# A change to a kernel

A Trainium2 kernel in raw Bass. Each change is traced through the code before it is run; then its result is given, and at the end why.

## The inputs

The reference program's inputs, by name, type and shape:

~~~text
x: float32 [16, 56, 256]
ctx_2048: float32 [16, 1500, 256]
L0_attn_w_qkv: float32 [768, 256]
L0_attn_w_out: float32 [256, 256]
L0_attn_w_c1: float32 [64, 256]
L0_attn_w_c2: float32 [1, 64]
L0_xattn_wq: float32 [256, 256]
L0_xattn_bq: float32 [256]
L0_xattn_wkv: float32 [512, 256]
L0_xattn_bkv: float32 [512]
L0_xattn_wp: float32 [256, 256]
L0_xattn_bp: float32 [256]
L0_ffn_gate_w: float32 [256, 8]
L0_ffn_gate_b: float32 [8]
L0_ffn_w1: float32 [8, 256, 1024]
L0_ffn_b1: float32 [8, 1024]
L0_ffn_w2: float32 [8, 1024, 256]
L0_ffn_b2: float32 [8, 256]
~~~

## The kernel

This version passes the check below. Parts that the changes do not touch are left out, as marked.

~~~python
from contextlib import ExitStack
import numpy as np
import concourse.bass as bass
from concourse import mybir
ALU = mybir.AluOpType
ACT = mybir.ActivationFunctionType
AX = mybir.AxisListType
F32 = mybir.dt.float32
F32R = mybir.dt.float32r
BF16 = mybir.dt.bfloat16
F16 = mybir.dt.float16
U32 = mybir.dt.uint32
I32 = mybir.dt.int32
B, S, D = 16, 56, 256
M = 1500
H, DH = 16, 16
E, F = 8, 1024
P = 128
CH = D // P
SP = 64
TILES = B * SP // P
HG = P // DH
# ... lines 23 to 25 left out
PAIRS = H // 2
QW = 2 * S
VW = DH + 1
CHUNKS, MC = 3, 500
MT = 125
# ... lines 31 to 40 stand in the diff
MASKED = -1e30
BANK_S = 0
BANK_T = 3
# ... lines 44 to 47 left out
BANK_A = 7
def decoder_layer(nc, x_tok, x_T, ctx_T, w_qkv_T, w_out_T, wq, bq_row, w_kv_T, bk_col, bv_row, wp, bp_row,
                  gate_w, gate_b_row, w1, b1, w2, b2, rope_cos, rope_sin, head_mask, pair_mask, causal, ident, iota_row, sel,
                  before, valid, dump, iota_tiles, out):
    with ExitStack() as ctx:
        def sb(name, shape, dt=F32):
            return ctx.enter_context(nc.sbuf_tensor(name, shape, dt))[:]
        def sem(name):
            return ctx.enter_context(nc.semaphore(name))
        ps = ctx.enter_context(nc.psum_tensor("ps", [P, 8, 512], F32))
# ... lines 58 to 60 left out
        iota8 = sb("iota8", [P, E])
# ... lines 62 to 66 left out
        before16 = sb("before16", [P, P], BF16)
        ones16 = sb("ones16", [P, P], BF16)
        valid_sb = sb("valid_sb", [P, 1])
        dump_sb = sb("dump_sb", [P, TILES, 2])
        iota_t = sb("iota_t", [P, GT])
        neg_half = sb("neg_half", [P, TILES])
        x1_all = sb("x1_all", [P, TILES, D])
        o_all = sb("o_all", [P, TILES, D])
        acc = x1_all
        comb = sb("comb", [P, 2, TILES])
# ... lines 77 to 97 stand in the diff
        wkv_lo = sb("wkv_lo", [P, CH, 2 * D], F32R)
# ... lines 99 to 137 stand in the diff
        a_st = sb("a_st", [P, 6])
        a_mv = sb("a_mv", [P, 2])
# ... lines 140 to 168 left out
        w_am = sm[:, 0:CH, 0:2]
        w_s = sm[:, CH:2 * CH, 0:2]
# ... lines 171 to 190 stand in the diff
        got = w1_sb.rearrange("p e c f -> p (e c f)").rearrange("p (k t n) -> p k t n", k=2, t=TILES)
        kv_in = sem("kv_in")
# ... lines 193 to 197 left out
        set_dve = sem("set_dve")
        set_pe = sem("set_pe")
        set_act = sem("set_act")
        set_pool = sem("set_pool")
        ctx_hi_done = sem("ctx_hi_done")
        ctx_lo_done = sem("ctx_lo_done")
        unit_done = sem("unit_done")
# ... lines 205 to 257 left out
        a_q1_done = sem("a_q1_done")
# ... lines 259 to 261 left out
        a_qlo_done = sem("a_qlo_done")
# ... lines 263 to 271 left out
        b_x2_kept = sem("b_x2_kept")
        b_tx2_done = sem("b_tx2_done")
        b_x2T_done = sem("b_x2T_done")
        b_gate_done = sem("b_gate_done")
        b_lg_done = sem("b_lg_done")
# ... lines 277 to 285 stand in the diff
        b1_in = sem("b1_in")
        b2_in = sem("b2_in")
        y_out = [sem(f"y_out{i}") for i in range(2)]
        tx_done = sem("tx_done")
# ... lines 290 to 299 left out
        f_var = sem("f_var")
        f_rstd = sem("f_rstd")
# ... lines 302 to 308 stand in the diff
        FOR_DEC = [(wqkv_sb[:], w_qkv_T), (cos_sb[:], rope_cos), (sin_sb[:], rope_sin), (id32[:], ident),
                   (hmask[:], head_mask), (pmask[:], pair_mask), (causal_sb[:], causal), (wout_sb[:], w_out_T)]
        SMALL = [(w_nat[0], wq), (w_nat[1], wp), (bq_b[:], bq_row), (bp_b[:], bp_row), (gw_sb[:], gate_w),
                 (gb_b[:], gate_b_row), (sel_sb[:], sel), (before32, before), (valid_sb[:], valid),
                 (dump_sb[:], dump), (iota_t[:], iota_tiles), (iota8[:], iota_row)]
        KEYS, VALUES = (0, 1), (2, 3)
        UNIT = ((0, 0), (0, 2), (0, 1), (0, 3), (1, 2), (1, 0), (2, 0), (1, 3), (1, 1), (2, 2), (2, 3), (2, 1))
        KEY_UNITS = [u for u in range(UNITS) if UNIT[u][1] in KEYS]
        C_FREE = (9 - UNITS, 0, 4)
        def key_place(par, c, g):
            return g if g == 1 else 2 * ((par + c) % 2)
        def key_turn(b, c, g):
            n = CHUNKS * b + c
            return n if g == 1 else n // 2
# ... lines 323 to 329 stand in the diff
        block = ctx.enter_context(nc.Block())
        at = {}
        @block.vector
        def _(dve):
            V = nc.vector
            def quantise(src, am, s, rs, t1, dst, own, n, rows):
                shape = [P, rows, D]
                V.tensor_reduce(am, src, AX.X, ALU.max, apply_absolute_value=True).then_inc(own, 1)
                dve.wait_ge(own, n + 1)
                V.tensor_scalar(s, am, 1.0 / 127.0, 1e-8, ALU.mult, ALU.max).then_inc(own, 1)
                dve.wait_ge(own, n + 2)
                V.reciprocal(rs, s).then_inc(own, 1)
                dve.wait_ge(own, n + 3)
                V.tensor_tensor(t1, src, rs.unsqueeze(2).to_broadcast(shape), ALU.mult).then_inc(own, 1)
                dve.wait_ge(own, n + 4)
                V.tensor_scalar(t1, t1, ROUND, ROUND - 127.0, ALU.add, ALU.max).then_inc(own, 1)
                dve.wait_ge(own, n + 5)
                V.tensor_scalar(dst, t1, ROUND + 127.0, ROUND, ALU.min, ALU.subtract).then_inc(own, 1)
            dve.wait_ge(kv_in, 16 * len(FOR_KV))
            V.tensor_copy(wkv_hi[:], wkv_raw).then_inc(set_dve, 1)
# ... lines 350 to 381 left out
            def o_step(b, par, t):
                rows = slice(SP * par, SP * par + S)
# ... lines 384 to 387 left out
                dst = o_all[rows, bass.ds(t, 1)].rearrange("p a (h d) -> p (a h) d", h=H)
# ... lines 389 to 392 left out
            def a_step(k, t):
# ... lines 394 to 415 left out
                elif k == 7:
                    dve.wait_ge(a_rs_done, t + 1)
                    dve.wait_ge(a_pv_done, t + 1)
                    for j in range(2):
                        rows = slice(SP * j, SP * j + SP)
                        src = ps[rows, BANK_A].rearrange("p (r j x) -> p r j x", r=PAIRS, j=2)[:, :, j]
# ... lines 422 to 459 left out
                elif k in (13, 14):
# ... lines 461 to 463 left out
                    V.tensor_tensor(low, ps[2 * PD:KS, BANK_A].rearrange("p (r n) -> p r n", r=4), low,
                                    ALU.subtract).then_inc(a_qlo_done, 1)
            def a_tail(k, t):
                if k == 4:
                    dve.wait_ge(a_masked, 2 * t + 2)
                    V.tensor_reduce(a_mx[:], a_s, AX.X, ALU.max).then_inc(a_max_done, 1)
                    dve.wait_ge(a_max_done, t + 1)
                    V.tensor_tensor(a_s, a_s, a_mx[:].unsqueeze(2).to_broadcast([P, H, SP]), ALU.subtract).then_inc(a_sub_done, 1)
            def kbd_part(j):
                dve.wait_ge(a_qkT_done, 1)
                for g in range(CH):
                    V.tensor_tensor(a_kbd[:, j, g], a_qkT[:, CH + g, SP * j:SP * j + SP].unsqueeze(1).to_broadcast([P, HG, SP]),
                                    hmask[:].unsqueeze(2).to_broadcast([P, HG, SP]), ALU.mult).then_inc(a_kbd_done, 1)
            def b_step(k, t):
                if k == 2:
                    dve.wait_ge(b_p_done, t + 1)
                    V.scalar_tensor_tensor(b_y, ps[:, BANK_A, 0:D], b_s[:], swp_b[:], ALU.mult, ALU.mult).then_inc(b_sum, 1)
                elif k == 5:
                    dve.wait_ge(b_gate_done, t + 1)
# ... lines 483 to 488 stand in the diff
                    o = o_all[:, bass.ds(t, 1)].rearrange("p a n -> p (a n)")
                    V.tensor_reduce(b_am[:], o, AX.X, ALU.max, apply_absolute_value=True).then_inc(b_grid, 1)
                    dve.wait_ge(b_grid, 5 * t + 1)
                    V.tensor_scalar(b_s[:], b_am[:], 1.0 / 127.0, 1e-8, ALU.mult, ALU.max).then_inc(b_grid, 1)
                    dve.wait_ge(b_grid, 5 * t + 2)
                    V.reciprocal(b_rs[:], b_s[:]).then_inc(b_grid, 1)
                    dve.wait_ge(b_grid, 5 * t + 3)
                    V.tensor_scalar(b_q, o, b_rs[:], ROUND, ALU.mult, ALU.add).then_inc(b_grid, 1)
                    dve.wait_ge(b_grid, 5 * t + 4)
                    V.tensor_scalar(b_q, b_q, ROUND - 127.0, ROUND + 127.0, ALU.max, ALU.min).then_inc(b_grid, 1)
                    dve.wait_ge(b_grid, 5 * t + 5)
                    V.tensor_scalar(b_oq[:], b_q, ROUND, None, ALU.subtract).then_inc(b_oq_done, 1)
                elif k == 2:
                    dve.wait_ge(b_sum, 3 * t + 1)
                    V.tensor_tensor(b_y, b_y, bp_b[:], ALU.add).then_inc(b_sum, 1)
                    dve.wait_ge(b_sum, 3 * t + 2)
                    V.tensor_tensor(b_y, b_y, x1_all[:, bass.ds(t, 1)].rearrange("p a n -> p (a n)"), ALU.add).then_inc(b_sum, 1)
# ... lines 506 to 547 left out
            for k in range(A_STEPS):
# ... lines 549 to 563 left out
                elif k == 7:
                    dve.wait_ge(set_dve, 18)
                    dve.wait_ge(set_act, 4)
# ... lines 567 to 573 stand in the diff
            batch(1, 1, 0, 1, True, None)
            for it in range(1, TILES - 1):
                batch(2 * it, 0, it, it + 1, True, it - 1)
                batch(2 * it + 1, 1, it, it + 1, True, it - 1)
# ... lines 578 to 584 stand in the diff
            def own(ins):
                ins.then_inc(p_dve, 1)
# ... lines 587 to 663 stand in the diff
            def y_step(g, par, n):
                e = dve.value_load(e_tab[0:1, bass.ds(g, 1)], min_val=0, max_val=E - 1)
                dve.wait_ge(m2_done, g + 1)
                if not (isinstance(n, int) and n == 0):
                    dve.wait_ge(y_out[par], 16 * n)
                V.tensor_tensor(y_sb[:, par], ps[:, Y_BANK + par, 0:D], b2_all[:, bass.ds(e, 1)].rearrange("p a n -> p (a n)"),
                                ALU.add).then_inc(y_ready, 1)
# ... lines 671 to 703 left out
        def _(sp):
            for dst, src in FOR_KV:
                sp.dma_start(dst, src[:]).then_inc(kv_in, 16)
            def load_x(t, first=False):
                if not first:
                    sp.wait_ge(a_y_done, t)
                sp.dma_start(a_x[:], x_tok[bass.ds(t, 1)].rearrange("a p n -> (a p) n")).then_inc(x_in, 16)
                sp.dma_start(a_xT[:], x_T[bass.ds(t, 1)].rearrange("a p c n -> (a p) c n")).then_inc(x_in, 16)
            def load_ctx(b, j, c, first=False):
                if not first:
                    sp.wait_ge(ctx_lo_done, CHUNKS * b + c - 1)
                sp.dma_start(ctx_raw[:, (CHUNKS * j + c) % 2], ctx_T[bass.ds(b, 1), c].rearrange("a p c n -> (a p) c n")).then_inc(ctx_in[(CHUNKS * j + c) % 2], 16)
            def keys(b, par, u):
                c, g = UNIT[u]
                i = key_place(par, c, g)
                sp.wait_ge(unit_out, UNITS * b + u + 1)
                sp.dma_start(k_dram[i], k_two[:, i]).then_inc(k_out[g], 16)
                sp.wait_ge(k_out[g], 16 * (CHUNKS * b + c + 1))
                for r, part in enumerate((0, 1, 0)):
                    sp.dma_start(k_st[PD * r:PD * r + PD, par, 4 * g:4 * g + 4, MC * c:MC * c + MC],
# ... lines 724 to 726 left out
            for dst, src in FOR_DEC:
                sp.dma_start(dst, src[:]).then_inc(dec_in, 16)
# ... lines 729 to 734 stand in the diff
                         k_st[KS:KA, 0, 0:1, 0:M].to_broadcast([KA - KS, 2 * PAIRS - 1, M])).then_inc(ones_in, 16)
# ... lines 736 to 743 stand in the diff
            load_x(1)
# ... lines 745 to 793 stand in the diff
            for g in range(GT - 3, GT):
                store_y(g, g % 2)
            for t in range(TILES):
                sp.wait_ge(f_out, t + 1)
                for j in range(2):
                    sp.dma_start(out[2 * t + j], o_all[SP * j:SP * j + S, t]).then_inc(out_done, 16)
            sp.wait_ge(out_done, 16 * B)
        @block.gpsimd
        def _(pool):
            nc.gpsimd.memset(ones[:], 1.0).then_inc(set_pool, 1)
            nc.gpsimd.memset(neg_half[:], -0.5).then_inc(set_pool, 1)
# ... lines 805 to 811 stand in the diff
            nc.gpsimd.memset(k_st[:, :, :, M:M + 4], 0.0).then_inc(set_pool, 1)
            pool.wait_ge(set_pool, 10)
            nc.gpsimd.memset(k_st[KS:KA, 0, 0, 0:M], SHIFT).then_inc(set_pool, 1)
            pool.wait_ge(set_pool, 11)
            nc.gpsimd.memset(v_sb[:, 0, :, :, DH:VW], 1.0).then_inc(set_pool, 1)
            def ctx_lo_step(b, j, c, first=False):
                if not first:
                    pool.wait_ge(unit_done, UNITS * b + C_FREE[c])
                k = (CHUNKS * j + c) % 2
                pool.wait_ge(ctx_hi_done, CHUNKS * b + c + 1)
                nc.gpsimd.tensor_tensor(ctx_lo[:, k], ctx_raw[:, k], ctx_hi[:, k].bitcast(F32),
                                        ALU.subtract).then_inc(ctx_lo_done, 1)
            def kbd_step(t, batches=(0, 1)):
                pool.wait_ge(a_qkT_done, t + 1)
                for g in range(CH):
                    for j in batches:
                        nc.gpsimd.tensor_tensor(
                            a_kbd[:, j, g],
                            a_qkT[:, CH + g, SP * j:SP * j + SP].unsqueeze(1).to_broadcast([P, HG, SP]),
                            hmask[:].unsqueeze(2).to_broadcast([P, HG, SP]), ALU.mult).then_inc(a_kbd_done, 1)
# ... lines 832 to 834 left out
            def b_rstd_step(t):
                pool.wait_ge(b_ln, 3 * t + 3)
                nc.gpsimd.tensor_tensor(b_rstd[:], b_ve[:], neg_half[:, 0:1], ALU.pow).then_inc(b_rstd_done, 1)
# ... lines 838 to 857 left out
            nc.gpsimd.memset(v_sb[:, 1, :, :, DH:VW], 1.0).then_inc(ones_v, 1)
# ... lines 859 to 861 left out
            def iteration(it, t_before):
                ctx_lo_step(2 * it + 1, 1, 1)
                kbd_step(it + 1)
                ctx_lo_step(2 * it + 1, 1, 2)
                ctx_lo_step(2 * it + 2, 0, 0)
                if t_before is not None:
                    b_rstd_step(t_before)
                ctx_lo_step(2 * it + 2, 0, 1)
                rstd_step(it + 1)
                ctx_lo_step(2 * it + 2, 0, 2)
                qbd_step(it + 1, 0, 0)
                ctx_lo_step(2 * it + 3, 1, 0)
# ... lines 874 to 898 stand in the diff
                pool.wait_ge(f_var, t + 1)
                nc.gpsimd.tensor_tensor(sm[:, 5, t:t + 1], sm[:, 4, t:t + 1], neg_half[:, 0:1], ALU.pow).then_inc(f_rstd, 1)
            for t in range(TILES):
                for k in range(2):
                    nc.gpsimd.indirect_dma_start(
                        out=got[:, k, t], out_offset=None, in_=ys,
                        in_offset=bass.IndirectOffsetOnAxis(ap=slot_gather[:, t, k:k + 1], axis=0)).then_inc(gathered[t], 16)
# ... lines 906 to 910 left out
        def _(act):
# ... lines 912 to 951 left out
            def a_step(k, t):
                if k == 1:
                    act.wait_ge(a_v_done, t + 1)
                    for j in range(2):
                        for hp in range(2):
                            src = ps[SP * j:SP * j + SP, BANK_A, 0:D].rearrange("p (r h d) -> p r h d", r=PAIRS, h=2)
# ... lines 958 to 964 left out
                elif k in (5, 6):
                    act.wait_ge(a_tp_done, 2 * t + k - 4)
                    copy(a_pT[:, 4 * (k - 5):4 * (k - 5) + 4], ps[:, BANK_A].rearrange("p (c n) -> p c n", c=4)).then_inc(a_pT_done, 1)
                elif k == 8:
                    act.wait_ge(a_to_done, t + 1)
                    copy(a_oT, ps[:, BANK_A, 0:D].rearrange("p (c n) -> p c n", c=CH)).then_inc(a_oT_done, 1)
                elif k == 9:
                    act.wait_ge(a_x1_done, t + 1)
                    copy(x1_all[:, bass.ds(t, 1)].rearrange("p a n -> p (a n)"), a_x1).then_inc(a_x1_kept, 1)
                elif k == 11:
                    act.wait_ge(a_txq_done, t + 1)
                    copy(a_xqT[:], ps[:, BANK_A].bitcast(BF16)[:, 0:D].rearrange("p (c n) -> p c n", c=CH)).then_inc(a_xqT_done, 1)
                elif k in (13, 14):
                    h = k - 13
                    act.wait_ge(a_tq_done, 2 * t + h + 1)
                    copy(q_st[:, 4 * h:4 * h + 4], ps[0:KS, BANK_A].rearrange("p (r n) -> p r n", r=4)).then_inc(a_qhi_done, 1)
            def b_step(k, t):
                if k == 1:
                    act.wait_ge(b_toq_done, t + 1)
                    copy(b_oqT, ps[:, BANK_A].bitcast(BF16)[:, 0:D].rearrange("p (c n) -> p c n", c=CH)).then_inc(b_oqT_done, 1)
                elif k == 4:
# ... lines 986 to 991 stand in the diff
                    us = unit_slots(slot) if units_on else []
                    row_step(b, j, p)
# ... lines 994 to 1023 left out
                batch(2 * it, 0, it + 1, True, it - 1)
                batch(2 * it + 1, 1, it + 1, True, it - 1)
            batch(B - 2, 0, None, True, TILES - 2)
# ... lines 1027 to 1036 stand in the diff
            nc.scalar.activation(warm[:], b1_col[:, 0, 0:1], ACT.Gelu_apprx_tanh)
            def gelu_step(g, par, first=False):
                e = act.value_load(e_tab[0:1, bass.ds(g, 1)], min_val=0, max_val=E - 1)
                if not first:
                    act.wait_ge(m2_done, g - 1)
                for i in range(2):
                    act.wait_ge(m1_done, 2 * g + i + 1)
                    for q in range(4):
                        last = nc.scalar.activation(hT[:, par, 4 * i + q], ps[:, H_BANK + 2 * par + i, P * q:P * q + P],
# ... lines 1046 to 1052 stand in the diff
                for par in range(2):
                    gelu_step(2 * it + 2 + par, par)
            gelu_step(GT - 1, 0)
        @block.tensor
        def _(pe):
            mm = nc.tensor.matmul
            def transpose(dst, src, n):
                return nc.tensor.transpose(dst, src, (id16 if src.dtype == BF16 else id32)[0:n, 0:n])
            def weights_step(n):
                pe.wait_ge(set_pool, 14)
                pe.wait_ge(set_dve, 2 + 8 * n + 6)
# ... lines 1064 to 1068 left out
                pe.wait_ge(set_dve, 2 + 8 * n + 8)
                mm(ps[:, BANK_T + n, 0:D], ones[:], w_diag[n].rearrange("p c n -> p (c n)"), start=True, stop=True).then_inc(set_pe, 1)
# ... lines 1071 to 1147 left out
            def a_step(k, t, first=False):
                A = ps[:, BANK_A]
# ... lines 1150 to 1209 left out
                elif k in (13, 14):
# ... lines 1211 to 1213 left out
                    else:
                        pe.wait_ge(a_qlo_done, 2 * t + 1)
                    for r in range(4):
                        last = transpose(A[0:KS, P * r:P * r + P], a_q3[:, 4 * h + r].rearrange("p i d -> p (i d)"), P)
                    last.then_inc(a_tq_done, 1)
            def b_step(k, t, beside=False):
                A = ps[:, BANK_A]
# ... lines 1221 to 1226 stand in the diff
                    last.then_inc(b_toq_done, 1)
                elif k == 2:
                    if beside:
                        pe.wait_ge(a_masked, 2 * t + 6)
                    pe.wait_ge(b_oqT_done, t + 1)
                    for c in range(CH):
                        last = mm(A[:, 0:D], b_oqT[:, c], wpqT[:, c], start=(c == 0), stop=(c == CH - 1))
                    last.then_inc(b_p_done, 1)
                elif k == 4:
                    if beside:
                        pe.wait_ge(a_oT_done, t + 3)
                    pe.wait_ge(b_x2_done, t + 1)
                    for c in range(CH):
                        last = transpose(A[:, P * c:P * c + P], b_x2[:, P * c:P * c + P], P)
                    last.then_inc(b_tx2_done, 1)
                elif k == 5:
                    if beside:
                        pe.wait_ge(a_y_done, t + 3)
                    pe.wait_ge(b_x2T_done, t + 1)
# ... lines 1246 to 1254 stand in the diff
                    us = unit_slots(slot) if units_on else []
                    shift_row(b, p)
# ... lines 1257 to 1307 left out
            batch(B - 2, 0, None, True, TILES - 2)
            batch(B - 1, 1, None, False, TILES - 2)
# ... lines 1310 to 1327 stand in the diff
                for c in range(CH):
                    last = transpose(ps[:, XG_BANK, P * c:P * c + P], xg[:, par, P * c:P * c + P], P)
                last.then_inc(tx_done, 1)
            def m1(g, par, n, first=False):
# ... lines 1332 to 1343 left out
            def m2(g, par, first=False):
                e = expert_of(g)
                if not first:
                    pe.wait_ge(y_ready, g - 1)
                for f in range(FT):
                    if f % 4 == 0:
                        pe.wait_ge(gelu_done, 2 * g + f // 4 + 1)
# ... lines 1351 to 1362 stand in the diff
            m2(1, 1, True)
            with pe.Fori(0, (GT - 5) // 2) as it:
# ... lines 1365 to 1395 left out
def kernel(x, ctx_2048, L0_attn_w_qkv, L0_attn_w_out, L0_attn_w_c1, L0_attn_w_c2, L0_xattn_wq, L0_xattn_bq,
# ... lines 1397 to 1402 left out
    def rows(v):
# ... lines 1404 to 1428 left out
~~~

## The check

Each version is built for the chip and then run in the instruction-level simulator with its race detector on. The run must end, and the outputs must be finite and agree with the reference within bounds. A version can fail by a data race, a semaphore race, a deadlock, NaN or inf, wrong values, a read of memory that it has not written, or a refusal by the build. The simulator fills memory that was never written with NaN and refuses most reads of bytes that still belong to an earlier tile.

## Change 1, to the kernel above

~~~diff
--- before.py
+++ after.py
@@ -31,10 +31,12 @@
 TPC = MC // MT
 UNITS = 4 * CHUNKS
 FT = F // P
-EARLY_W2 = 3
 A_STEPS = 15
 GT = 2 * B * S // P + E - 1
-DUMP = GT * P
+REGION = B * S // P
+XT = E * REGION + GT - 2 * B * S // P
+DUMP = XT * P
+ROUTE = 17
 EPS = 1e-5
 ROUND = 12582912.0
 SHIFT = 4096.0
@@ -77,21 +79,30 @@
         slot_gather = sb("slot_gather", [P, TILES, 2], U32)
         slot_scatter = sb("slot_scatter", [P, TILES, 2], U32)
         e_tab = sb("e_tab", [P, GT], I32)
+        r_tab = sb("r_tab", [P, GT], I32)
+        base8 = sb("base8", [P, E])
+        r_top = sb("r_top", [P, E])
+        r_idx = sb("r_idx", [P, E], U32)
+        r_idxf = sb("r_idxf", [P, E])
+        r_sel = sb("r_sel", [P, 2, E])
+        r_slots = sb("r_slots", [P, E])
+        r_prod = sb("r_prod", [P, 2, E])
+        r_slot = sb("r_slot", [P, 2])
+        r_gap = sb("r_gap", [P, 1])
+        r_exp = sb("r_exp", [P, 1])
+        r_den = sb("r_den", [P, 1])
+        oh16 = sb("oh16", [P, E], BF16)
+        ohsum = sb("ohsum", [P, E], BF16)
+        b1_nat = sb("b1_nat", [E * FT, P])
+        b1_col = sb("b1_col", [P, E, FT])
         sm = sb("sm", [P, 16, TILES])
         zeros = sb("zeros", [P, D])
-        w_mark = sb("w_mark", [P, E])
-        scan_t = sb("scan_t", [P, 2, 4 + TILES, E])
         scan_e = sb("scan_e", [P, 2, 4 + E])
         lg_all = sb("lg_all", [P, TILES, E])
         whole = sb
         attention = ExitStack()
         def sb(name, shape, dt=F32):
             return attention.enter_context(nc.sbuf_tensor(name, shape, dt))[:]
-        cos_sb = sb("cos_sb", [P, DH])
-        sin_sb = sb("sin_sb", [P, 2, DH // 2])
-        hmask = sb("hmask", [P, HG])
-        causal_sb = sb("causal_sb", [P, SP])
-        sel_sb = sb("sel_sb", [P, 32])
         wqkv_sb = sb("wqkv_sb", [P, CH, 3 * D])
         wout_sb = sb("wout_sb", [P, CH, D])
         wkv_hi = sb("wkv_hi", [P, CH, 2 * D], F32R)
@@ -99,39 +110,44 @@
         wqqT = sb("wqqT", [P, CH, D], BF16)
         swq_b = sb("swq_b", [P, D])
         bq_b = sb("bq_b", [P, D])
+        ctx_raw = sb("ctx_raw", [P, 2, CH, MC])
+        ctx_hi = sb("ctx_hi", [P, 2, CH, MC], F32R)
+        ctx_lo = sb("ctx_lo", [P, 2, CH, MC], F32R)
+        a_t1 = sb("a_t1", [P, 2 * D])
+        a_qkT = sb("a_qkT", [P, 4, P])
+        a_kbd = sb("a_kbd", [P, 2, CH, HG, SP])
+        a_s = sb("a_s", [P, H, SP])
+        a_vb = sb("a_vb", [P, PAIRS, 2, 32])
+        a_o = sb("a_o", [P, D])
+        a_oT = sb("a_oT", [P, CH, P])
+        a_y = sb("a_y", [P, D])
+        a_x1 = sb("a_x1", [P, D])
+        a_x = sb("a_x", [P, D])
+        a_xT = sb("a_xT", [P, CH, P])
+        a_xqT = sb("a_xqT", [P, CH, P], BF16)
+        cos_sb = sb("cos_sb", [P, DH])
+        sin_sb = sb("sin_sb", [P, 2, DH // 2])
+        hmask = sb("hmask", [P, HG])
+        causal_sb = sb("causal_sb", [P, SP])
+        sel_sb = sb("sel_sb", [P, 32])
         bv_b = sb("bv_b", [P, D])
         bk_sb = sb("bk_sb", [P, CH])
-        ctx_raw = sb("ctx_raw", [P, 2, CH, MC])
         v_sb = sb("v_sb", [P, 2, M // MT, H, VW])
         pT = sb("pT", [P, 3, M // MT, QW])
         oT_sb = sb("oT_sb", [P, PAIRS, QW])
         id_f16 = sb("id_f16", [P, QW], F16)
         nm_row = sb("nm_row", [P, KA], F16)
-        a_t1 = sb("a_t1", [P, 2 * D])
         a_t2 = sb("a_t2", [P, 2 * D])
-        a_qkT = sb("a_qkT", [P, 4, P])
-        a_kbd = sb("a_kbd", [P, 2, CH, HG, SP])
-        a_s = sb("a_s", [P, H, SP])
         a_p = a_s[:].rearrange("p h s -> p (h s)")
-        a_vb = sb("a_vb", [P, PAIRS, 2, 32])
-        a_o = sb("a_o", [P, D])
-        a_oT = sb("a_oT", [P, CH, P])
-        a_y = sb("a_y", [P, D])
-        a_x1 = sb("a_x1", [P, D])
         a_q1 = sb("a_q1", [P, D])
         a_pT = a_kbd[:, 0].rearrange("p c h s -> p (c h s)").rearrange("p (r n) -> p r n", r=PAIRS)
-        ctx_hi = sb("ctx_hi", [P, 2, CH, MC], F32R)
-        ctx_lo = sb("ctx_lo", [P, 2, CH, MC], F32R)
         k_two = sb("k_two", [P, CH + 1, 2, MC], F16)
         k_st = sb("k_st", [KA, 2, PAIRS, M + 4], F16)
         q_st = sb("q_st", [KS, PAIRS, P], F16)
         qbd = sb("qbd", [KA, 2, PAIRS, 2, S], F16)
         pmask = sb("pmask", [KS, 2])
         a_q3 = a_s[:].rearrange("p h s -> p (h s)")[:, 0:PAIRS * KS].rearrange("p (r i d) -> p r i d", r=PAIRS, i=3)
-        a_x = sb("a_x", [P, D])
-        a_xT = sb("a_xT", [P, CH, P])
         a_xq = sb("a_xq", [P, D], BF16)
-        a_xqT = sb("a_xqT", [P, CH, P], BF16)
         a_mx = sb("a_mx", [P, H])
         a_rs = sb("a_rs", [P, H])
         a_sum = sb("a_sum", [P, H])
@@ -171,20 +187,19 @@
         w_rs = sm[:, 2 * CH:3 * CH, 0:2]
         attention.close()
         sb = whole
+        w2_sb = sb("w2_sb", [P, E, FT, D])
         w1_sb = sb("w1_sb", [P, 2, CH, F])
-        w2_sb = sb("w2_sb", [P, E, FT, D])
         hT = sb("hT", [P, 2, FT, P])
-        sm8 = sb("sm8", [P, 16, TILES, E])
+        n_tiles = sb("n_tiles", [P, E])
         e_cmp = sb("e_cmp", [P, GT, E])
         e_sum = sb("e_sum", [P, GT])
-        oh16 = sb("oh16", [P, TILES, E], BF16)
-        idx8 = sb("idx8", [P, TILES, E], U32)
+        e_done = sb("e_done", [P, GT, E])
+        t_done = sb("t_done", [P, GT])
+        t_row = sb("t_row", [P, GT])
         st8 = sb("st8", [P, TILES, 6])
         mv8 = sb("mv8", [P, TILES, 2])
         xg = sb("xg", [P, 2, D])
         xgT = sb("xgT", [P, 2, CH, P])
-        b1_nat = sb("b1_nat", [E * FT, P])
-        b1_col = sb("b1_col", [P, E, FT])
         b2_all = sb("b2_all", [P, E, D])
         y_sb = sb("y_sb", [P, 2, D])
         warm = sb("warm", [P, 1])
@@ -277,9 +292,9 @@
         p_dve = sem("p_dve")
         p_pe = sem("p_pe")
         p_act = sem("p_act")
-        w_in = [sem(f"w_in{e}") for e in range(E)]
+        w2_in = sem("w2_in")
+        route = sem("route")
         w1_in = [sem(f"w1_in{i}") for i in range(2)]
-        w_ready = sem("w_ready")
         zeroed = sem("zeroed")
         scattered = sem("scattered")
         xg_in = [sem(f"xg_in{i}") for i in range(2)]
@@ -302,7 +317,7 @@
         f_out = sem("f_out")
         k_dram = nc.dram_tensor("k_dram", (CH + 1, P, 2, MC), F16).ap()
         xs = nc.dram_tensor("xs", (DUMP + 2 * TILES * P, D), F32).ap()
-        ys = nc.dram_tensor("ys", (GT * P, D), F32).ap()
+        ys = nc.dram_tensor("ys", (XT * P, D), F32).ap()
         xs_tiles = xs[0:DUMP].rearrange("(g p) n -> g p n", p=P)
         ys_tiles = ys.rearrange("(g p) n -> g p n", p=P)
         FOR_KV = [(wkv_raw, w_kv_T), (bk_sb[:], bk_col), (bv_b[:], bv_row)]
@@ -323,7 +338,7 @@
         def unit_slots(slot):
             edges = [0, 1, 3, 4, 6, 7, 9, 10, UNITS]
             return list(range(edges[slot - 1], edges[slot]))
-        B_SLOTS = {3: 0, 5: 1, 6: 2, 9: 3, 10: 4, 11: 5}
+        B_SLOTS = {3: 0, 5: 1, 6: 2, 9: 3, 10: 4, 11: 5, 13: 6, 14: 7, 15: 8}
         B_TAILS = {3: 0, 7: 2, 9: 3}
         A_AT = {s: s - 1 if s < 6 else s - 2 for s in range(1, 2 + A_STEPS) if s != 6}
         A_AT_ACT = {s: k for s, k in A_AT.items() if k not in (4, 9)} | {6: 4, 12: 9}
@@ -483,6 +498,44 @@
                     V.tensor_tensor(lg_all[:, bass.ds(t, 1)].rearrange("p a e -> p (a e)"), ps[:, BANK_A, 0:E], gb_b[:],
                                     ALU.add).then_inc(b_lg_done, 1)
                     dve.wait_ge(b_x2_kept, t + 1)
+                elif k == 6:
+                    n = ROUTE * t
+                    lg = lg_all[:, t]
+                    dve.wait_ge(b_lg_done, t + 1)
+                    V.max(r_top[:], lg).then_inc(route, 1)
+                    dve.wait_ge(route, n + 1)
+                    V.max_index(r_idx[:], r_top[:], lg).then_inc(route, 1)
+                    V.tensor_tensor(r_gap[:], r_top[:, 1:2], r_top[:, 0:1], ALU.subtract).then_inc(route, 1)
+                    dve.wait_ge(route, n + 2)
+                    V.tensor_copy(r_idxf[:], r_idx[:]).then_inc(route, 1)
+                    dve.wait_ge(route, n + 4)
+                    for i in range(2):
+                        V.tensor_scalar(r_sel[:, i], iota8[:], r_idxf[:, i:i + 1], valid_sb[:], ALU.is_equal, ALU.mult).then_inc(route, 1)
+                    dve.wait_ge(route, n + 6)
+                    V.tensor_tensor(oh16[:], r_sel[:, 0], r_sel[:, 1], ALU.add).then_inc(route, 1)
+                elif k == 7:
+                    n = ROUTE * t
+                    dve.wait_ge(p_pe, t + 1)
+                    V.tensor_tensor(r_slots[:], ps[:, BANK_A, 0:E], base8[:], ALU.add).then_inc(route, 1)
+                    dve.wait_ge(route, n + 8)
+                    for i in range(2):
+                        V.tensor_tensor(r_prod[:, i], r_sel[:, i], r_slots[:], ALU.mult).then_inc(route, 1)
+                    dve.wait_ge(route, n + 10)
+                    V.tensor_reduce(r_slot[:], r_prod[:], AX.X, ALU.add).then_inc(route, 1)
+                    dve.wait_ge(route, n + 11)
+                    V.tensor_tensor(slot_scatter[:, t], r_slot[:], dump_sb[:, t], ALU.add).then_inc(route, 1)
+                    V.tensor_copy(slot_gather[:, t], r_slot[:]).then_inc(route, 1)
+                elif k == 8:
+                    n = ROUTE * t
+                    dve.wait_ge(p_act, t + 1)
+                    V.tensor_scalar(r_den[:], r_exp[:], 1.0, None, ALU.add).then_inc(route, 1)
+                    dve.wait_ge(route, n + 14)
+                    V.reciprocal(comb[:, 0, t:t + 1], r_den[:]).then_inc(route, 1)
+                    dve.wait_ge(route, n + 15)
+                    V.tensor_tensor(comb[:, 1, t:t + 1], r_exp[:], comb[:, 0, t:t + 1], ALU.mult).then_inc(route, 1)
+                    if t < TILES - 1:
+                        V.tensor_tensor(ohsum[:], ohsum[:], oh16[:], ALU.add).then_inc(route, 1)
+                    dve.wait_ge(route, n + 16)
             def b_tail(k, t):
                 if k == 0:
                     dve.wait_ge(o_done, 2 * (t + 1))
@@ -567,7 +620,8 @@
                     dve.wait_ge(set_pool, 15)
                     V.tensor_scalar(swq_b[:], swq_b[:], DH ** -0.5, None, ALU.mult).then_inc(set_dve, 1)
                     V.tensor_scalar(bq_b[:], bq_b[:], DH ** -0.5, None, ALU.mult).then_inc(set_dve, 1)
-                    dve.wait_ge(set_dve, 20)
+                    V.tensor_scalar(base8[:], iota8[:], float(REGION * P), None, ALU.mult).then_inc(set_dve, 1)
+                    dve.wait_ge(set_dve, 21)
             max_step(0, 0)
             row_halves(0, 0)
             batch(0, 0, 0, 1, True, None)
@@ -578,7 +632,7 @@
             batch(B - 2, 0, TILES - 1, None, True, TILES - 2)
             batch(B - 1, 1, TILES - 1, None, False, TILES - 2)
             o_step(B - 1, 1, TILES - 1)
-            for k in range(6):
+            for k in range(8):
                 b_step(k, TILES - 1)
                 b_tail(k, TILES - 1)
             n = [0]
@@ -587,77 +641,30 @@
                 n[0] += 1
             def settle():
                 dve.wait_ge(p_dve, n[0])
-            dve.wait_ge(b_lg_done, TILES)
-            lg, top, sel1, sel2, slots = lg_all, sm8[:, 1], sm8[:, 3], sm8[:, 4], sm8[:, 5]
-            for t in range(TILES):
-                own(V.max(top[:, t], lg[:, t]))
+            dve.wait_ge(p_pe, TILES + 1)
+            own(V.tensor_scalar(n_tiles[:], ps[:, 6, 0:E], 1.0 / P, (P - 1.0) / P - 0.5 + 0.5 / P, ALU.mult, ALU.add))
             settle()
-            for t in range(TILES):
-                own(V.max_index(idx8[:, t], top[:, t], lg[:, t]))
-            own(V.tensor_tensor(sm[:, 7], top[:, :, 1], top[:, :, 0], ALU.subtract))
-            at["gaps"] = n[0]
+            own(V.tensor_scalar(scan_e[:, 0, 4:], n_tiles[:], ROUND, ROUND, ALU.add, ALU.subtract))
             settle()
-            own(V.tensor_copy(sm8[:, 2], idx8[:]))
-            settle()
-            for i, dst in enumerate((sel1, sel2)):
-                own(V.tensor_tensor(dst, iota8[:].unsqueeze(1).to_broadcast([P, TILES, E]),
-                                    sm8[:, 2, :, i:i + 1].to_broadcast([P, TILES, E]), ALU.is_equal))
-            settle()
-            for dst in (sel1, sel2):
-                own(V.tensor_scalar(dst, dst, valid_sb[:], None, ALU.mult))
-            settle()
-            own(V.tensor_tensor(oh16[:], sel1, sel2, ALU.add))
-            at["choices"] = n[0]
-            dve.wait_ge(p_act, 1)
-            own(V.tensor_scalar(sm[:, 10], sm[:, 8], 1.0, None, ALU.add))
-            settle()
-            own(V.reciprocal(comb[:, 0], sm[:, 10]))
-            settle()
-            own(V.tensor_tensor(comb[:, 1], sm[:, 8], comb[:, 0], ALU.mult))
-            dve.wait_ge(p_pe, 2)
-            tot = ps[:, 6, 0:TILES * E].rearrange("p (t e) -> p t e", e=E)
-            rank = ps[:, 5, 0:TILES * E].rearrange("p (t e) -> p t e", e=E)
-            own(V.tensor_copy(scan_t[:, 0, 4:], tot))
-            settle()
-            for i, step in enumerate((1, 2, 4)):
-                own(V.tensor_tensor(scan_t[:, (i + 1) % 2, 4:], scan_t[:, i % 2, 4:], scan_t[:, i % 2, 4 - step:4 + TILES - step], ALU.add))
-                settle()
-            cum = scan_t[:, 1, 3:3 + TILES]
-            count = scan_t[:, 1, 3 + TILES]
-            tiles, first = sm8[:, 8, 0], sm8[:, 8, 1]
-            own(V.tensor_scalar(tiles, count, 1.0 / P, (P - 1.0) / P - 0.5 + 0.5 / P, ALU.mult, ALU.add))
-            settle()
-            tiles = scan_e[:, 0, 4:]
-            own(V.tensor_scalar(tiles, sm8[:, 8, 0], ROUND, ROUND, ALU.add, ALU.subtract))
-            settle()
-            own(V.tensor_copy(sm8[:, 8, 0], tiles))
+            own(V.tensor_copy(n_tiles[:], scan_e[:, 0, 4:]))
             for i, step in enumerate((1, 2, 4)):
                 own(V.tensor_tensor(scan_e[:, (i + 1) % 2, 4:], scan_e[:, i % 2, 4:], scan_e[:, i % 2, 4 - step:4 + E - step], ALU.add))
                 settle()
-            tiles, ends = sm8[:, 8, 0], scan_e[:, 1, 4:]
-            own(V.tensor_tensor(first, ends, tiles, ALU.subtract))
+            ends = scan_e[:, 1, 4:]
             own(V.tensor_tensor(e_cmp[:], iota_t[:].unsqueeze(2).to_broadcast([P, GT, E]),
                                 ends.unsqueeze(1).to_broadcast([P, GT, E]), ALU.is_ge))
             settle()
             own(V.tensor_reduce(e_sum[:], e_cmp[:], AX.X, ALU.add))
-            own(V.tensor_scalar(first, first, float(P), None, ALU.mult))
+            own(V.tensor_tensor(e_done[:], e_cmp[:], n_tiles[:].unsqueeze(1).to_broadcast([P, GT, E]), ALU.mult))
             settle()
             own(V.tensor_scalar(e_tab[:], e_sum[:], E - 1.0, None, ALU.min))
-            at["tiles known"] = n[0]
-            own(V.tensor_tensor(slots, rank, cum, ALU.add))
+            at["experts known"] = n[0]
+            own(V.tensor_reduce(t_done[:], e_done[:], AX.X, ALU.add))
+            own(V.scalar_tensor_tensor(t_row[:], e_sum[:], float(REGION), iota_t[:], ALU.mult, ALU.add))
             settle()
-            own(V.tensor_tensor(slots, slots, first.unsqueeze(1).to_broadcast([P, TILES, E]), ALU.add))
-            settle()
-            for i, dst in enumerate((sel1, sel2)):
-                own(V.tensor_tensor(dst, dst, slots, ALU.mult))
-            settle()
-            slot_f = sm8[:, 9].rearrange("p t e -> p (t e)")[:, 0:2 * TILES].rearrange("p (t k) -> p t k", k=2)
-            for i, src in enumerate((sel1, sel2)):
-                own(V.tensor_reduce(slot_f[:, :, i], src, AX.X, ALU.add))
-            settle()
-            own(V.tensor_tensor(slot_scatter[:], slot_f, dump_sb[:], ALU.add))
-            at["slots"] = n[0]
-            own(V.tensor_copy(slot_gather[:], slot_f))
+            own(V.tensor_tensor(r_tab[:], t_row[:], t_done[:], ALU.subtract))
+            at["rows known"] = n[0]
+            b_step(8, TILES - 1)
             def xgT_step(g, par):
                 dve.wait_ge(tx_done, g + 1)
                 V.tensor_copy(xgT[:, par], ps[:, XG_BANK, 0:D].rearrange("p (c n) -> p c n", c=CH)).then_inc(xgT_done, 1)
@@ -729,6 +736,7 @@
             load_ctx(0, 0, 1, True)
             for dst, src in SMALL:
                 sp.dma_start(dst, src[:]).then_inc(small_in, 16)
+            sp.dma_start(b1_nat[:], b1.rearrange("e (f p) -> (e f) p", p=P)).then_inc(b1_in, 16)
             load_ctx(0, 0, 2)
             sp.wait_ge(set_pool, 11)
             sp.dma_start(k_st[KS:KA].rearrange("p a r n -> p (a r) n")[:, 1:, 0:M],
@@ -736,8 +744,6 @@
             keys(0, 0, 0)
             load_ctx(1, 1, 0)
             keys(0, 0, 2)
-            sp.wait_ge(set_pool, 5)
-            sp.dma_start(xs_tiles.rearrange("g p n -> p g n"), zeros[:].unsqueeze(1).to_broadcast([P, GT, D])).then_inc(zeroed, 16)
             keys(0, 0, 5)
             load_ctx(1, 1, 1)
             keys(0, 0, 6)
@@ -745,49 +751,64 @@
             keys(0, 0, 8)
             load_ctx(1, 1, 2)
             keys(0, 0, 11)
-            def two_batches(it, last=False):
+            def clear(tiles, i):
+                a = XT // 9 * i
+                sp.dma_start(tiles[a:a + XT // 9].rearrange("g p n -> p g n"),
+                             zeros[:].unsqueeze(1).to_broadcast([P, XT // 9, D])).then_inc(zeroed, 16)
+            def two_batches(it, unclear=None, last=False):
                 for j in range(2):
                     b, b_next = 2 * it + 1 + j, 2 * it + 2 + j
                     for u in KEY_UNITS:
+                        if unclear is not None and 0 < KEY_UNITS.index(u) + 6 * j < 10:
+                            clear(unclear, KEY_UNITS.index(u) + 6 * j - 1)
                         if u == 8 and j == 1 and not last:
                             load_x(it + 2)
                         keys(b, 1 - j, u)
                         if u in (0, 5, 8):
                             load_ctx(b_next, j, (0, 5, 8).index(u))
-            with sp.Fori(0, TILES - 2) as it:
+            two_batches(0, xs_tiles)
+            two_batches(1, ys_tiles)
+            with sp.Fori(2, TILES - 2) as it:
                 two_batches(it)
-            two_batches(TILES - 2, True)
+            two_batches(TILES - 2, last=True)
             for u in KEY_UNITS:
                 keys(B - 1, 1, u)
+            sp.wait_ge(unit_done, UNITS * B)
+            sp.wait_ge(ctx_lo_done, CHUNKS * B)
+            sp.wait_ge(a_qlo_done, 2 * TILES)
+            for e in range(E):
+                sp.dma_start(w2_sb[:, e], w2[e]).then_inc(w2_in, 16)
             sp.wait_ge(o_done, B)
             sp.wait_ge(b_lg_done, TILES)
             sp.wait_ge(b_x2_kept, TILES)
-            sp.dma_start(b1_nat[:], b1.rearrange("e (f p) -> (e f) p", p=P)).then_inc(b1_in, 16)
-            for e in range(EARLY_W2):
-                sp.dma_start(w2_sb[:, e], w2[e]).then_inc(w_in[e], 16)
             sp.dma_start(b2_all[:], b2.unsqueeze(0).to_broadcast([P, E, D])).then_inc(b2_in, 16)
             def load_w1(g, par):
                 e = sp.value_load(e_tab[0:1, bass.ds(g, 1)], min_val=0, max_val=E - 1)
                 sp.dma_start(w1_sb[:, par], w1[bass.ds(e, 1)].rearrange("a p c n -> (a p) c n")).then_inc(w1_in[par], 16)
-            sp.wait_ge(p_dve, at["tiles known"])
+            sp.wait_ge(p_dve, at["experts known"])
             load_w1(0, 0)
             load_w1(1, 1)
-            def load_xg(g, par):
-                sp.dma_start(xg[:, par], xs_tiles[bass.ds(g, 1)].rearrange("a p n -> (a p) n")).then_inc(xg_in[par], 16)
+            def row_tile(g):
+                return bass.ds(sp.value_load(r_tab[0:1, bass.ds(g, 1)], min_val=0, max_val=XT - 1), 1)
+            def load_xg(g, par, read=None):
+                rows = row_tile(g)
+                if read is not None:
+                    sp.wait_ge(tx_done, read)
+                sp.dma_start(xg[:, par], xs_tiles[rows].rearrange("a p n -> (a p) n")).then_inc(xg_in[par], 16)
             def store_y(g, par):
+                rows = row_tile(g)
                 sp.wait_ge(y_ready, g + 1)
-                sp.dma_start(ys_tiles[bass.ds(g, 1)].rearrange("a p n -> (a p) n"), y_sb[:, par]).then_inc(y_out[par], 16)
+                sp.dma_start(ys_tiles[rows].rearrange("a p n -> (a p) n"), y_sb[:, par]).then_inc(y_out[par], 16)
+            sp.wait_ge(p_dve, at["rows known"])
             sp.wait_ge(scattered, 16 * 2 * TILES)
             load_xg(0, 0)
             load_xg(1, 1)
-            sp.wait_ge(tx_done, 1)
-            load_xg(2, 0)
+            load_xg(2, 0, 1)
             with sp.Fori(0, (GT - 3) // 2) as it:
                 for par in range(2):
                     sp.wait_ge(m1_done, 4 * it + 2 + 2 * par)
                     load_w1(2 * it + 2 + par, par)
-                    sp.wait_ge(tx_done, 2 * it + 2 + par)
-                    load_xg(2 * it + 3 + par, 1 - par)
+                    load_xg(2 * it + 3 + par, 1 - par, 2 * it + 2 + par)
                     store_y(2 * it + par, par)
             sp.wait_ge(m1_done, 2 * GT - 4)
             load_w1(GT - 1, 0)
@@ -805,7 +826,7 @@
             nc.gpsimd.memset(a_vb[:], 0.0).then_inc(set_pool, 1)
             nc.gpsimd.memset(ones16[:], 1.0).then_inc(set_pool, 1)
             nc.gpsimd.memset(zeros[:], 0.0).then_inc(set_pool, 1)
-            nc.gpsimd.memset(scan_t[:, :, 0:4], 0.0).then_inc(set_pool, 1)
+            nc.gpsimd.memset(ohsum[:], 0.0).then_inc(set_pool, 1)
             nc.gpsimd.memset(scan_e[:, :, 0:4], 0.0).then_inc(set_pool, 1)
             nc.gpsimd.memset(o_all[:], 0.0).then_inc(set_pool, 1)
             nc.gpsimd.memset(nm_row[:], 0.0).then_inc(set_pool, 1)
@@ -874,25 +895,25 @@
                 qbd_step(it + 1, 0, 1)
                 for h in range(2):
                     qbd_step(it + 1, 1, h)
-            iteration(0, None)
-            with pool.Fori(1, TILES - 1) as it:
-                iteration(it, it - 1)
-            ctx_lo_step(B - 1, 1, 1)
-            ctx_lo_step(B - 1, 1, 2)
-            b_rstd_step(TILES - 2)
-            b_rstd_step(TILES - 1)
-            pool.wait_ge(zeroed, 16)
-            pool.wait_ge(p_dve, at["slots"])
-            for t in range(TILES):
+            def scatter(t):
+                pool.wait_ge(route, ROUTE * t + 12)
+                pool.wait_ge(b_x2_kept, t + 1)
                 for k in range(2):
                     nc.gpsimd.indirect_dma_start(
                         out=xs, out_offset=bass.IndirectOffsetOnAxis(ap=slot_scatter[:, t, k:k + 1], axis=0),
                         in_=acc[:, t], in_offset=None).then_inc(scattered, 16)
-            for e in range(EARLY_W2, E):
-                nc.gpsimd.dma_start(w2_sb[:, e], w2[e]).then_inc(w_in[e], 16)
-            for e in range(E):
-                pool.wait_ge(w_in[e], 16)
-                nc.gpsimd.memset(w_mark[:, e:e + 1], 0.0).then_inc(w_ready, 1)
+            iteration(0, None)
+            for it in range(1, TILES - 1):
+                iteration(it, it - 1)
+                if it == 1:
+                    pool.wait_ge(zeroed, 16 * 9)
+                scatter(it - 1)
+            ctx_lo_step(B - 1, 1, 1)
+            ctx_lo_step(B - 1, 1, 2)
+            b_rstd_step(TILES - 2)
+            scatter(TILES - 2)
+            b_rstd_step(TILES - 1)
+            scatter(TILES - 1)
             pool.wait_ge(y_out[0], 16 * (GT - GT // 2))
             pool.wait_ge(y_out[1], 16 * (GT // 2))
             def last_rstd(t):
@@ -986,6 +1007,11 @@
                     act.wait_ge(b_tx2_done, t + 1)
                     copy(b_x2T, ps[:, BANK_A, 0:D].rearrange("p (c n) -> p c n", c=CH)).then_inc(b_x2T_done, 1)
                     copy(acc[:, bass.ds(t, 1)].rearrange("p a n -> p (a n)"), b_x2).then_inc(b_x2_kept, 1)
+                elif k == 7:
+                    act.wait_ge(route, ROUTE * t + 3)
+                    if t > 0:
+                        act.wait_ge(route, ROUTE * t - 1)
+                    nc.scalar.activation(r_exp[:], r_gap[:], ACT.Exp).then_inc(p_act, 1)
             def batch(b, j, t_next, units_on, t_before):
                 for slot in range(1, PAIRS + 1):
                     p, even = slot - 1, slot % 2 == 0
@@ -1027,10 +1053,8 @@
             batch(B - 1, 1, None, False, TILES - 2)
             exp_step(B - 1, PAIRS - 1, 2)
             oT_step(B - 1, 1)
-            for k in range(6):
+            for k in range(8):
                 b_step(k, TILES - 1)
-            act.wait_ge(p_dve, at["gaps"])
-            nc.scalar.activation(sm[:, 8], sm[:, 7], ACT.Exp).then_inc(p_act, 1)
             act.wait_ge(b1_T, 1)
             copy(b1_col[:].rearrange("p e f -> p (e f)"), ps[:, B1_BANK, 0:E * FT]).then_inc(b1_out, 1)
             act.wait_ge(b1_out, 1)
@@ -1046,7 +1070,7 @@
                                                     ACT.Gelu_apprx_tanh,
                                                     bias=b1_col[:, bass.ds(e, 1), 4 * i + q:4 * i + q + 1].rearrange("p a n -> p (a n)"))
                     last.then_inc(gelu_done, 1)
-            act.wait_ge(p_dve, at["tiles known"])
+            act.wait_ge(p_dve, at["experts known"])
             gelu_step(0, 0, True)
             gelu_step(1, 1, True)
             with act.Fori(0, (GT - 3) // 2) as it:
@@ -1221,6 +1245,8 @@
                 if k == 1:
                     if beside:
                         pe.wait_ge(a_masked, 2 * t + 6)
+                    elif t == TILES - 1:
+                        pe.wait_ge(route, ROUTE * (t - 1) + 8)
                     pe.wait_ge(b_oq_done, t + 1)
                     for c in range(CH):
                         last = transpose(A.bitcast(BF16)[:, P * c:P * c + P], b_oq[:, P * c:P * c + P], P)
@@ -1246,9 +1272,19 @@
                     for c in range(CH):
                         last = mm(A[:, 0:E], b_x2T[:, c], gw_sb[:, c], start=(c == 0), stop=(c == CH - 1))
                     last.then_inc(b_gate_done, 1)
+                elif k == 7:
+                    if beside:
+                        pe.wait_ge(a_q1_done, t + 3)
+                    pe.wait_ge(route, ROUTE * t + 7)
+                    last = mm(A[:, 0:E], before16[:], oh16[:], start=True, stop=(t == 0))
+                    if t > 0:
+                        last = mm(A[:, 0:E], ones16[:], ohsum[:], start=False, stop=True)
+                    last.then_inc(p_pe, 1)
             def b_over(k, t):
                 if k in (1, 2, 4, 5):
                     pe.wait_ge({1: b_oqT_done, 2: b_sum, 4: b_x2T_done, 5: b_lg_done}[k], 3 * t + 1 if k == 2 else t + 1)
+                elif k == 7:
+                    pe.wait_ge(route, ROUTE * t + 8)
             def batch(b, j, t_next, units_on, t_before):
                 for slot in range(1, PAIRS + 1):
                     p, even = slot - 1, slot % 2 == 0
@@ -1310,18 +1346,15 @@
             for p in (PAIRS - 2, PAIRS - 1):
                 pv(B - 1, 1, p)
             o_back(B - 1, 1)
-            for k in range(6):
+            for k in range(8):
                 b_step(k, TILES - 1)
+            mm(ps[:, 6, 0:E], ones16[:], oh16[:], start=True, stop=False)
+            mm(ps[:, 6, 0:E], ones16[:], ohsum[:], start=False, stop=True).then_inc(p_pe, 1)
             pe.wait_ge(b1_in, 16)
+            pe.wait_ge(route, ROUTE * (TILES - 1) + 8)
             transpose(ps[:, B1_BANK, 0:E * FT], b1_nat[:], E * FT).then_inc(b1_T, 1)
-            pe.wait_ge(p_dve, at["choices"])
-            choices = oh16[:].rearrange("p t e -> p (t e)")
-            mm(ps[:, 5, 0:TILES * E], before16[:], choices, start=True, stop=True).then_inc(p_pe, 1)
-            mm(ps[:, 6, 0:TILES * E], ones16[:], choices, start=True, stop=True).then_inc(p_pe, 1)
             def expert_of(g):
-                e = pe.value_load(e_tab[0:1, bass.ds(g, 1)], min_val=0, max_val=E - 1)
-                pe.wait_ge(w_ready, e + 1)
-                return e
+                return pe.value_load(e_tab[0:1, bass.ds(g, 1)], min_val=0, max_val=E - 1)
             def tx(g, par, n):
                 pe.wait_ge(xg_in[par], 16 * (n + 1))
                 pe.wait_ge(xgT_done, g)
@@ -1351,12 +1384,13 @@
                     last = mm(ps[:, Y_BANK + par, 0:D], hT[:, par, f],
                               w2_sb[:, bass.ds(e, 1), f].rearrange("p a n -> p (a n)"), start=(f == 0), stop=(f == FT - 1))
                 last.then_inc(m2_done, 1)
-            pe.wait_ge(p_dve, at["tiles known"])
+            pe.wait_ge(p_dve, at["experts known"])
             tx(0, 0, 0)
             m1(0, 0, 0, True)
             tx(1, 1, 0)
             m1(1, 1, 0, True)
             tx(2, 0, 1)
+            pe.wait_ge(w2_in, 16 * E)
             m2(0, 0, True)
             m1(2, 0, 1)
             tx(3, 1, 1)
~~~

### Trace

1. The diff in order.
- Constants: REGION=7, GT=21, XT=56+21-14=63, DUMP=8064, ROUTE=17.
- Persistent SBUF: r_* tiles, base8, oh16, ohsum, b1_nat and b1_col added; scan_t and w_mark removed.
- Attention buffers reordered; w2_sb now comes first in the later overlay.
- Semaphores: w2_in and route added; w_in and w_ready removed. ys grows to XT*P rows.
- DVE: b_step 6, 7, 8, base8, new tile tables, r_tab.
- SP: b1 load moved earlier; nine clears of xs and nine of ys on `zeroed`; early w2 loads; row_tile.
- Pool: scatter(t) inside the loop.
- ACT: exp in b_step 7. PE: rank matmuls in BANK_A, totals in bank 6, waits on w2_in.

2. Does route number correctly? Step 6 gives max 1, max_index 2, gap 3, copy 4, selections 5 and 6, oh16 7. Step 7 gives slots 8, products 9 and 10, reduce 11, slot_scatter 12, slot_gather 13. Step 8 gives 14, 15, 16, and ohsum 17. For t=0 scatter waits 12; for t=3 it waits 63, which is 17*3+12; for t=7 it waits 131. The final tile stops at 16 and its last wait is n+16. ACT waits 17t+3, the gap. The numbering closes.

3. Can oh16 or ohsum be overwritten while PE reads it? PE signals p_pe after both matmuls. DVE waits `p_pe, t + 1` in step 7 before updating ohsum in step 8. The next oh16 write waits n+6 of the next tile, which includes the previous 17. PE's next read waits 17t+7, again past the ohsum update. The last tile skips the update, and bank 6 receives oh16 plus ohsum, the full total. p_pe reaches 9, as waited.

4. Is BANK_A free in step 7? Step 12 of tile t+2 runs in slot 14 beside it, and PE waits `a_q1_done, t + 3`. b_over(7) then waits 17t+8, the DVE read, before step 13 can write. The last tile's step 1 waits 17*6+8=110. The interior lines of a_step 12 are left out; the printed numbers agree.

5. Do indices stay in range? An expert holds at most 896 rows, seven tiles. Its base is e*896, below 7168. A padding tile has row tile 56+g-total; with total at least 14 and g=20 this is at most 62, inside XT=63. Slot plus dump depends on the host's dump array, whose lines are left out.

6. Does early w2_sb hit live data? Its size is 8*8*256*4=65536 bytes. Below it in order: wqkv/wout/wkv to 16384, wqqT/swq_b/bq_b to 19456, three ctx buffers to 43456, a_t1 45504, a_qkT 47552, a_kbd 55744, a_s 59840, a_vb 61888, a_o 62912, a_oT 63936, a_y 64960, and a_x1 partly. SP waits `unit_done, UNITS * B`, `ctx_lo_done, CHUNKS * B` and `a_qlo_done, 2 * TILES`. The units release the weights and ctx_hi/lo, and Pool's subtractions release ctx_raw. The last qlo follows the last transposes, and ACT's x1 copy comes before its step-14 copy. Whether b_ temporaries alias this range is in left-out lines. The named buffers close.

7. The other overlays start at 65536: w1_sb to 81920, hT to 90112. w1 loads after "experts known", hT is written later still, and b2_all follows `o_done, B`. PE waits all 128 of w2_in before m2.

8. Was zeros' guard lost with `sp.wait_ge(set_pool, 5)`? SP still waits `set_pool, 11` earlier, and zeros is memset before that. Closed.

9. Who completes the clears? In two_batches(0, xs_tiles), KEY_UNITS has six entries. The index plus 6j takes 0..11, so values 1..9 issue clears 0..8, each of 7 tiles, covering 63. Then two_batches(1, ys_tiles) issues nine more. All eighteen end in `.then_inc(zeroed, 16)`, for a total of 288.

10. Is there a wait between the xs set and the ys set? SP waits on k_out, unit_out, ctx_lo_done and a_y_done between them, none fed by zeroed. Those progress waits make the earlier clears old, but they do not prove completion. The Trainium skill's page "DMA: Bandwidth & Descriptors" says completion is not FIFO per issuing engine, and that two DMAs in flight sharing one semaphore can let a threshold pass before the earlier one has landed.

11. When does Pool wait? It runs iteration(1), then `pool.wait_ge(zeroed, 16 * 9)`. iteration(1) contains ctx_lo_step(4,0,*) and ctx_lo_step(5,1,0), which need ctx loads that SP issues inside two_batches(1) for b_next=4 and 5. The load for b_next=5, c=0 is issued at j=1 after u=0, so the ys clears at indices 1..6 have already been issued. At Pool's wait up to 15 or more clears may be outstanding. The threshold 144 can be met by eight xs clears plus one ys clear, or by partial increments of several. Could a different semaphore separate them? None is printed.

12. What follows? scatter(0) writes xs straight after this ambiguous wait, so an unfinished xs clear is not excluded by it. The wait has no unique set of increments on the printed code.

13. Is the ys half awaited anywhere? No printed wait asks for 288. store_y writes ys rows under y_ready only, so its ordering against the ys clears is also unproved. That is a possible DRAM write-write race, much later than Pool's wait.

14. Weighing: routing counts, overlays and PSUM handovers close. The `zeroed` wait is the first fault: one threshold at half of eighteen increments, with the second half in flight by construction. The unordered ys writes come second. A semaphore race is forecast. Doubt remains over whether the detector treats one queue's DMAs as ordered.

Verdict before the run: it fails with a semaphore race (chance of passing: 27 in 100).

### Result

The version passed the check.

## Why change 1 passed

A near version failed with a data race:

~~~text
RaceCondition: Single-core race (core 0)
WRITE(ys) without proper synchronization with prior op WRITE(ys) that updates y_out1 to 144, but this WRITE only waited on y_out1 >= 128. Both are SDMA packets (numbered per (queue, engine) ring, over the whole run, in the order their producers registered them): prior is packets on HWDGE queue of SP (qSPDynamicHW) engines 0,1,2,3,4,5,6,7,8,9,10,11,12,13,14,15 (#548 on engine 0); current is packets on HWDGE queue of SP (qSPDynamicHW) engines 0,1,2,3,4,5,6,7,8,9,10,11,12,13,14,15 (#550 on engine 0): same ring (engine 0), but no packet from #548 up to (not including) #550 carries DMB or WB, and a [cut]
[cut]
~~~

From that version to this one (the hunks that bear on the fault; 4 others are left out):

~~~diff
--- before.py
+++ after.py
@@ -35,5 +35,5 @@
 GT = 2 * B * S // P + E - 1
 REGION = B * S // P
-XT = E * REGION + 1
+XT = E * REGION + GT - 2 * B * S // P
 DUMP = XT * P
 ROUTE = 17
@@ -663,7 +663,5 @@
             own(V.scalar_tensor_tensor(t_row[:], e_sum[:], float(REGION), iota_t[:], ALU.mult, ALU.add))
             settle()
-            own(V.tensor_tensor(t_row[:], t_row[:], t_done[:], ALU.subtract))
-            settle()
-            own(V.tensor_scalar(r_tab[:], t_row[:], XT - 1.0, None, ALU.min))
+            own(V.tensor_tensor(r_tab[:], t_row[:], t_done[:], ALU.subtract))
             at["rows known"] = n[0]
             b_step(8, TILES - 1)
~~~

The easiest break is two tiles of the loop sharing one row tile of `ys`. In the near version `XT = E * REGION + 1` and the clamp `XT - 1.0` sent every padding tile to row tile 56. Its message reports WRITE(ys) after WRITE(ys), prior updating `y_out1` to 144 with only 128 waited on. The message does not name the tiles; likely they are g=17, the ninth odd store, and g=18. `y_ready` orders a store after its result, not after the preceding store, and the Trainium skill's DMA page says two DMAs on one engine and queue are not ordered.

Here `V.tensor_tensor(r_tab[:], t_row[:], t_done[:], ALU.subtract)` has no clamp. For padding, `e_sum` is 8, so the row tile is 56+g-total, different for each g. Real tiles get 7e plus their index within the expert. With total at least 14 and g at most 20, the top is 62, inside XT=63.

The split `zeroed` count holds too. After each clear, `keys` waits on `k_out` for a 128-partition store issued later. By the DMA page that store uses 16 engines, and each engine's increment lands after its earlier writes. All xs clears have therefore landed before the first ys clear is issued. That the checker credits this order is likely, since the run passed; chip behaviour is not run.

The trace in hindsight. Step 10 went wrong: "they do not prove completion". It cited that completion is not FIFO, but not the same page's rule that the increment is a strongly ordered write, landing after every earlier write from that engine. The non-FIFO warning concerns a later DMA on fewer engines. `sp.dma_start(k_dram[i], k_two[:, i]).then_inc(k_out[g], 16)` spans 128 partitions, as the clears do, and SP waits for its full count.

Step 11's "15 or more clears may be outstanding" confused issued with unfinished: `keys` follows every clear and waits, so 144 can come only from the nine xs clears. Steps 12, 13 and 14 fall with it. The later `keys` waits also put the ys clears before any `store_y`.

Step 5 checked only the range of the row tiles. No step asked whether two stores could share one, though 7e plus index and 56+g-total show them distinct. That was the real risk.

To carry over. When output tiles are placed through a computed table, check that concurrent DMA writes get distinct rows, padding included, as well as rows in range. Before calling a shared DMA semaphore ambiguous, look for a full-count wait on a later DMA of the same queue that uses the same 16 engines.
